# A change to a kernel

A Trainium2 kernel in Tile for eight cores. Each change is traced through the code before it is run; then its result is given, and at the end why.

## The inputs

From the reference program:

~~~python
kernel_name = 'mk_seq_preln_d1_jaxref_r2_1cf509'
_drawn_inputs = setup_float32
def setup_float32(seed: int=0):
    np.random.seed(seed)
    _w = jnp.asarray
    def _L0_attn_setup():
        import jax, jax.numpy as jnp
        import numpy as np
        key = jax.random.key(0)
        ks = jax.random.split(key, 5)
        B, S, D = (2, 1024, 512)
        scale = 0.02
        return {'x': jax.random.normal(ks[0], (B, S, D), dtype=jnp.float32), 'q_proj_weight': jax.random.normal(ks[1], (D, D), dtype=jnp.float32) * scale, 'k_proj_weight': jax.random.normal(ks[2], (D, D), dtype=jnp.float32) * scale, 'v_proj_weight': jax.random.normal(ks[3], (D, D), dtype=jnp.float32) * scale, 'o_proj_weight': jax.random.normal(ks[4], (D, D), dtype=jnp.float32) * scale}
    _L0_attn_in = _L0_attn_setup()
    def _L0_ffn_setup():
        import jax, jax.numpy as jnp
        import numpy as np
        FP8_MAX = 448.0
        def quant_fp8(x):
            amax = jnp.max(jnp.abs(x)).astype(jnp.float32)
            scale = jnp.minimum(FP8_MAX / jnp.maximum(amax, 1e-12), FP8_MAX)
            x_fp8 = jnp.clip(x * scale, -FP8_MAX, FP8_MAX).astype(jnp.float8_e4m3fn)
            return (x_fp8, 1.0 / scale)
        key = jax.random.key(0)
        k1, k2, k3 = jax.random.split(key, 3)
        B, S, IN, OUT = (4, 4096, 512, 512)
        input = jax.random.normal(k1, (B, S, IN), dtype=jnp.float32)
        bound = 1.0 / np.sqrt(IN)
        weight = jax.random.uniform(k2, (OUT, IN), dtype=jnp.float32, minval=-bound, maxval=bound)
        bias = jax.random.uniform(k3, (OUT,), dtype=jnp.float32, minval=-bound, maxval=bound)
        return {'input': input, 'weight': weight, 'bias': bias}
    _L0_ffn_in = _L0_ffn_setup()
    _d = {'L0_attn_x': _L0_attn_in['x'], 'L0_attn_q_proj_weight': _L0_attn_in['q_proj_weight'], 'L0_attn_k_proj_weight': _L0_attn_in['k_proj_weight'], 'L0_attn_v_proj_weight': _L0_attn_in['v_proj_weight'], 'L0_attn_o_proj_weight': _L0_attn_in['o_proj_weight'], 'L0_ffn_weight': _L0_ffn_in['weight'], 'L0_ffn_bias': _L0_ffn_in['bias']}
    _x0 = _d['L0_attn_x']
    _d['L0_attn_x'] = jax.random.normal(jax.random.fold_in(jax.random.key(0), 1), (8, 1024, 512), dtype=_x0.dtype)
    del _x0
    return _d
def setup_float32(seed=0):
    import zlib
    import numpy as np
    out = dict(_drawn_inputs(seed))
    spreads = {}
    factors = {'L0_attn_q_proj_weight': 8.0,
     'L0_attn_k_proj_weight': 8.0,
     'L0_attn_v_proj_weight': 2.849,
     'L0_attn_o_proj_weight': 2.816,
     'L0_ffn_bias': 4.124}
    for name, (base, spread) in spreads.items():
        noise = np.random.default_rng([zlib.crc32(name.encode()), seed]).standard_normal(out[name].shape)
        drawn = base * np.exp(spread * noise) if base else spread * noise
        out[name] = jnp.asarray(drawn.astype(out[name].dtype))
    for name, factor in factors.items():
        out[name] = (out[name] * factor).astype(out[name].dtype)
    return out
def setup_inputs():
    return {k: jnp.asarray(v).astype(jnp.bfloat16) for k, v in setup_float32(0).items()}
~~~

## The kernel

This version passes the check below.

~~~python
import functools
from contextlib import ExitStack
import ml_dtypes
import numpy as np
import concourse.bass as bass
from concourse import mybir
from concourse.libnrt import (
    PhysicalAddress,
    get_dma_mask_from_physical,
    logical_to_physical_core_id,
)
F32 = mybir.dt.float32
BF16 = mybir.dt.bfloat16
U16 = mybir.dt.uint16
ALU = mybir.AluOpType
ACTF = mybir.ActivationFunctionType
AX = mybir.AxisListType
GROUPS = [list(range(8))]
NODE = 128
HEADS = 16
HD = 32
SCALE = float(HD) ** -0.5
OFFSET = 65.0 / SCALE
def input_shard_spec():
    return {"L0_attn_x": (("core_a", "core_b", "hbm"), None, None)}
@functools.cache
def _route(node_id_4, phys):
    phys_of = [logical_to_physical_core_id(lg, node_id_4, trn_type="TRN2") for lg in range(NODE)]
    lg = phys_of.index(phys)
    root = phys_of[lg - lg % 8]
    return lg % 8, root, get_dma_mask_from_physical(phys, root)
def kernel(tc, ins, outs):
    nc = tc.nc
    x_d = ins["L0_attn_x"]
    w_d = {
        "q": ins["L0_attn_q_proj_weight"],
        "k": ins["L0_attn_k_proj_weight"],
        "v": ins["L0_attn_v_proj_weight"],
        "o": ins["L0_attn_o_proj_weight"],
        "f": ins["L0_ffn_weight"],
    }
    b_d = ins["L0_ffn_bias"]
    out = outs[0]
    with (
        tc.tile_pool(name="const", bufs=1) as const,
        tc.tile_pool(name="big", bufs=1) as big,
        tc.tile_pool(name="work", bufs=3) as work,
        tc.tile_pool(name="ptile", bufs=12) as ptile,
        tc.tile_pool(name="ps", bufs=5, space=bass.MemoryType.PSUM) as ps,
        tc.tile_pool(name="pbg", bufs=2, space=bass.MemoryType.PSUM) as pbg,
        tc.tile_pool(name="pav", bufs=1, space=bass.MemoryType.PSUM) as pav,
        ExitStack() as early_stack,
    ):
        early = early_stack.enter_context(tc.tile_pool(name="early", bufs=1))
        def inline(arr, name):
            d = nc.inline_tensor(arr.astype(ml_dtypes.bfloat16), name=f"{name}_c")
            t = const.tile([128, 128], BF16, name=name)
            return t, d
        low = np.tril(np.ones((128, 128), bool))
        ident, ident_d = inline(np.eye(128), "ident")
        tri, tri_d = inline(np.where(low, 0.0, -1e30), "tri")
        triT, triT_d = inline(np.where(low.T, 0.0, -1e30), "triT")
        identf_d = nc.inline_tensor(np.eye(128, dtype=np.float32), name="identf_c")
        identf = const.tile([128, 128], F32, name="identf")
        biasb = const.tile([128, 512], BF16, name="biasb")
        xs = early.tile([128, 8, 512], BF16, name="xs")
        x_r = x_d[0].rearrange("(t p) d -> p t d", p=128)
        wn = {nm: early.tile([128, 4, 512], BF16, name=f"wn_{nm}") for nm in "qkvof"}
        def load_w(nm):
            nc.sync.dma_start(out=wn[nm][:], in_=w_d[nm].rearrange("(c p) d -> p c d", p=128))
        for t in range(4):
            nc.sync.dma_start(out=xs[:, t], in_=x_r[:, t])
        nc.sync.dma_start(out=ident[:], in_=ident_d[:])
        load_w("q")
        load_w("k")
        nc.sync.dma_start(out=tri[:], in_=tri_d[:])
        nc.sync.dma_start(out=triT[:], in_=triT_d[:])
        load_w("v")
        nc.sync.dma_start(out=xs[:, 4:8], in_=x_r[:, 4:8])
        load_w("o")
        load_w("f")
        nc.sync.dma_start(out=identf[:], in_=identf_d[:])
        nc.sync.dma_start(out=biasb[:], in_=b_d[:].partition_broadcast(128))
        ones = const.tile([128, 128], BF16, name="ones")
        nc.vector.memset(ones[:], 1.0)
        onesf = const.tile([1, 128], F32, name="onesf")
        nc.vector.memset(onesf[:], 1.0)
        eps = const.tile([128, 1], F32, name="eps")
        nc.vector.memset(eps[:], 1e-5)
        nc.scalar.preload_act_table_set("natural_log_exp_and_others")
        xnT = early.tile([128, 4, 1024], BF16, name="xnT")
        wT = {nm: (big if nm == "f" else early).tile([128, 4, 512], BF16, name=f"wT_{nm}") for nm in "qkvof"}
        qT = early.tile([128, 4, 1024], BF16, name="qT")
        kT = early.tile([128, 4, 1024], BF16, name="kT")
        va = early.tile([128, 8, HEADS, 34], BF16, name="va")
        nc.vector.memset(va[:, :, :, 32:33], 1.0)
        x2 = big.tile([128, 8, 512], F32, name="x2")
        hT = big.tile([128, 4, 1024], BF16, name="hT")
        amax = const.tile([128, 8], F32, name="amax")
        nmq = [const.tile([128, 4, 4, 32], BF16, name=f"nmq{i}") for i in range(2)]
        for i in range(2):
            nc.vector.memset(nmq[i][:], 0.0)
        flip = [0]
        def copy(out_ap, in_ap, eng=None):
            if eng is None:
                flip[0] ^= 1
                eng = "v" if flip[0] else "s"
            if eng == "v":
                nc.vector.tensor_copy(out=out_ap, in_=in_ap)
            else:
                nc.scalar.copy(out=out_ap, in_=in_ap)
        def bg_f32(name):
            return pbg.tile([128, 512], F32, name=name, tag="bg")
        def bg_b16(name):
            return pbg.tile([128, 8, 128], BF16, name=name, tag="bg")
        def stats(src):
            st = work.tile([128, 6], F32, name="st")
            nc.vector.bn_stats(out=st[:], in_=src)
            mv = work.tile([128, 2], F32, name="mv")
            nc.vector.bn_aggr(out=mv[:], in_=st[:])
            ln = work.tile([128, 1], F32, name="ln")
            nc.scalar.activation(ln[:], mv[:, 1:2], ACTF.Ln, bias=eps[:])
            rs = work.tile([128, 1], F32, name="rs")
            nc.scalar.activation(rs[:], ln[:], ACTF.Exp, scale=-0.5)
            return mv, rs
        def layernorm(dst, src):
            mv, rs = stats(src)
            nc.vector.tensor_scalar(
                out=dst, in0=src, scalar1=mv[:, 0:1], scalar2=rs[:], op0=ALU.subtract, op1=ALU.mult
            )
        def transpose_w(nm, src, half, eng):
            p = bg_b16("pw")
            for j in range(8):
                dc, kc = 2 * half + j // 4, j % 4
                nc.tensor.transpose(p[:, j], src[:, kc, dc * 128 : (dc + 1) * 128], ident[:])
            copy(wT[nm][:, 2 * half : 2 * half + 2].rearrange("p a (c k) -> p (a c) k", c=4), p[:], eng)
        def xn_tile(t, eng):
            xn = work.tile([128, 512], BF16, name="xn")
            layernorm(xn[:], xs[:, t])
            p = bg_b16("px")
            for dc in range(4):
                nc.tensor.transpose(p[:, dc], xn[:, dc * 128 : (dc + 1) * 128], ident[:])
            copy(xnT[:, :, t * 128 : (t + 1) * 128], p[:, 0:4], eng)
        def proj_qk(nm, g, c, eng):
            p = bg_f32("pqk")
            for dc in range(4):
                nc.tensor.matmul(
                    p[:],
                    wT[nm][:, dc, g * 128 : (g + 1) * 128],
                    xnT[:, dc, c * 512 : (c + 1) * 512],
                    start=dc == 0,
                    stop=dc == 3,
                )
            copy((qT if nm == "q" else kT)[:, g, c * 512 : (c + 1) * 512], p[:], eng)
        def proj_v(t, eng):
            p = bg_f32("pv")
            for dc in range(4):
                nc.tensor.matmul(
                    p[:], xnT[:, dc, t * 128 : (t + 1) * 128], wT["v"][:, dc], start=dc == 0, stop=dc == 3
                )
            copy(va[:, t, :, 0:32], p[:].rearrange("p (h e) -> p h e", h=HEADS), eng)
        negs = {}
        NS = 64
        kd = []
        for g in range(4):
            kd.append(early.tile([128, 4, 128], BF16, name=f"kd{g}"))
            nc.gpsimd.memset(kd[g][:], 0.0)
        def spread_k(g):
            for j in range(4):
                r = 32 * j
                nc.gpsimd.tensor_copy(out=kd[g][r : r + 32, j], in_=kT[r : r + 32, g, 0:128])
        def standin_max(g, c):
            nm = nmq[g % 2]
            for half in range(2):
                p = bg_f32("pst")
                for i in range(2):
                    q0 = c * 512 + (2 * half + i) * 128
                    nc.tensor.matmul(
                        p[:, 4 * i * NS : 4 * (i + 1) * NS],
                        qT[:, g, q0 : q0 + 128],
                        kd[g][:, :, 0:NS],
                        start=i == 0,
                        stop=i == 1,
                        skip_group_check=True,
                    )
                mx = work.tile([128, 2, 4], F32, name="mx")
                nc.vector.tensor_reduce(
                    out=mx[:], in_=p[:].rearrange("p (b h k) -> p b h k", h=4, b=2), axis=AX.X, op=ALU.max
                )
                lo = 1 if c == 0 and half == 0 else 0
                nc.vector.tensor_scalar(
                    out=nm[:, 2 * half + lo : 2 * half + 2, :, 0],
                    in0=mx[:, lo:2],
                    scalar1=-1.0,
                    scalar2=-OFFSET,
                    op0=ALU.mult,
                    op1=ALU.add,
                )
        def standin_first(g):
            nm = nmq[g % 2]
            p = bg_f32("pst")
            nc.tensor.matmul(p[:], qT[:, g, 0:128], kd[g][:].rearrange("p h k -> p (h k)"), start=True, stop=True)
            p3 = p[:].rearrange("p (h k) -> p h k", h=4)
            nc.vector.tensor_tensor(
                out=p3, in0=p3, in1=tri[:].unsqueeze(1).to_broadcast([128, 4, 128]), op=ALU.add
            )
            mx = work.tile([128, 4], F32, name="mx0")
            nc.vector.tensor_reduce(out=mx[:], in_=p3, axis=AX.X, op=ALU.max)
            nc.vector.tensor_scalar(out=nm[:, 0, :, 0], in0=mx[:], scalar1=-1.0, scalar2=None, op0=ALU.mult)
        def standin_t(g, c, eng):
            nm = nmq[g % 2]
            pt = bg_b16("ptn")
            for qb in range(4):
                nc.tensor.transpose(pt[:, qb], nm[:, qb].rearrange("p h e -> p (h e)"), ident[:])
            negT = work.tile([128, 512], BF16, name="negT")
            copy(negT[:], pt[:, 0:4].rearrange("p a b -> p (a b)"), eng)
            negs[(g, c)] = negT
        avs = {}
        attn_cs = {}
        rinv = const.tile([128, 4, 4, 8], F32, name="rinv")
        def scores(g, c, kp):
            negT = negs[(g, c // 2)]
            n0 = (c % 2) * 256
            diag = kp == c
            w = 384 if diag else 512
            sp = [ps.tile([128, 512], F32, name="s", tag="s") for j in range(4)]
            for i in range(2):
                lo = 128 if diag and i else 0
                for j in range(4):
                    r = 32 * j
                    nc.tensor.matmul(
                        sp[j][:, 256 * i : 256 * (i + 1) - lo],
                        kT[r : r + 32, g, (2 * kp + i) * 128 : (2 * kp + i + 1) * 128],
                        qT[r : r + 32, g, c * 256 + lo : (c + 1) * 256],
                        start=i == 0,
                        stop=False,
                        skip_group_check=True,
                    )
            if diag:
                for i in range(2):
                    for j in range(4):
                        r = 32 * j
                        nc.tensor.matmul(
                            sp[j][:, 256 * i : 256 + 128 * i],
                            ones[r : r + 32, :],
                            negT[r : r + 32, n0 + 128 * i : n0 + 256],
                            start=False,
                            stop=False,
                            skip_group_check=True,
                        )
                for j in range(4):
                    nc.tensor.matmul(
                        sp[j][:].rearrange("p (a b) -> p a b", a=2)[:, :, 0:128],
                        ident[:],
                        triT[:].unsqueeze(1).to_broadcast([128, 2, 128]),
                        start=False,
                        stop=True,
                        skip_group_check=True,
                    )
            else:
                for j in range(4):
                    r = 32 * j
                    nc.tensor.matmul(
                        sp[j][:].rearrange("p (a b) -> p a b", a=2),
                        ones[r : r + 32, :],
                        negT[r : r + 32, n0 : n0 + 256].unsqueeze(1).to_broadcast([32, 2, 256]),
                        start=False,
                        stop=True,
                        skip_group_check=True,
                    )
            pts = []
            for j in range(4):
                pt = ptile.tile([128, 512], BF16, name="pt")
                nc.scalar.activation(pt[:, 0:w], sp[j][:, 0:w], ACTF.Exp, scale=SCALE)
                pts.append(pt)
            return pts
        def av(g, c, kp, pts):
            diag = kp == c
            if kp == 0:
                avs[(g, c)] = pav.tile([128, 2, 4, 33], F32, name="av")
            acc = avs[(g, c)]
            for j in range(4):
                for i in range(2):
                    for qb in range(2):
                        if diag and i and not qb:
                            continue
                        o = 256 if diag and i else 256 * i + 128 * qb
                        nc.tensor.matmul(
                            acc[:, qb, j],
                            pts[j][:, o : o + 128],
                            va[:, 2 * kp + i, 4 * g + j, 0:33],
                            start=kp == 0 and j == 0 and i == 0 and qb == 0,
                            stop=diag and j == 3 and i == 1,
                            skip_group_check=True,
                        )
            if not diag:
                return
            rl = rinv[:, c, g].rearrange("p (b h) -> p b h", b=2)
            nc.vector.reciprocal(out=rl, in_=acc[:, :, :, 32])
            b0 = 2 * (c % 2)
            nc.vector.tensor_tensor(
                out=attn_cs[c // 2][:, b0 : b0 + 2, g * 128 : (g + 1) * 128].rearrange("p b (h e) -> p b h e", h=4),
                in0=acc[:, :, :, 0:32],
                in1=rl.unsqueeze(3).to_broadcast([128, 2, 4, 32]),
                op=ALU.mult,
            )
        def post_a(c, qb, eng):
            t = 4 * c + qb
            p = bg_b16("pat")
            for dc in range(4):
                nc.tensor.transpose(p[:, dc], attn_cs[c][:, qb, dc * 128 : (dc + 1) * 128], ident[:])
            aT = work.tile([128, 4, 128], BF16, name="aT")
            copy(aT[:], p[:, 0:4], eng)
            po = bg_f32("po")
            for dc in range(4):
                nc.tensor.matmul(po[:], aT[:, dc], wT["o"][:, dc], start=dc == 0, stop=dc == 3)
            nc.vector.tensor_tensor(out=x2[:, t], in0=po[:], in1=xs[:, t], op=ALU.add)
        h16s = {}
        def post_b(c, qb):
            t = 4 * c + qb
            h32 = work.tile([128, 512], F32, name="h32")
            layernorm(h32[:], x2[:, t])
            h16 = work.tile([128, 512], BF16, name="h16")
            nc.gpsimd.tensor_copy(out=h16[:], in_=h32[:])
            nc.vector.tensor_reduce(
                out=amax[:, t : t + 1], in_=h32[:], axis=AX.X, op=ALU.max, apply_absolute_value=True
            )
            nc.gpsimd.tensor_tensor(out=x2[:, t], in0=x2[:, t], in1=biasb[:], op=ALU.add)
            h16s[t] = h16
        def post_c(c, qb, eng):
            t = 4 * c + qb
            ph = bg_b16("ph")
            for dc in range(4):
                nc.tensor.transpose(ph[:, dc], h16s[t][:, dc * 128 : (dc + 1) * 128], ident[:])
            copy(hT[:, :, t * 128 : (t + 1) * 128], ph[:, 0:4], eng)
        def part_max(dst, col):
            p = bg_f32("pm")
            nc.tensor.transpose(p[0:1, 0:128], col, identf[:])
            nc.vector.tensor_reduce(out=dst, in_=p[0:1, 0:128], axis=AX.X, op=ALU.max)
        def quant_scale(sc, am):
            a = work.tile([1, 1], F32, name="qa")
            nc.vector.tensor_scalar(out=a[:], in0=am, scalar1=1e-12, scalar2=None, op0=ALU.max)
            nc.vector.reciprocal(out=a[:], in_=a[:])
            nc.vector.tensor_scalar(out=sc[:, 0:1], in0=a[:], scalar1=448.0, scalar2=448.0, op0=ALU.mult, op1=ALU.min)
            nc.vector.reciprocal(out=sc[:, 1:2], in_=sc[:, 0:1])
        def bcast(sc, name):
            p = bg_f32("pb")
            nc.tensor.matmul(p[:, 0:2], onesf[:], sc, start=True, stop=True)
            dst = const.tile([128, 2], F32, name=name)
            nc.vector.tensor_copy(out=dst[:], in_=p[:, 0:2])
            return dst
        def round_e4m3(dst, src, scale, shape):
            y = work.tile(shape, BF16, name="qy", tag=f"qy{shape}")
            nc.vector.tensor_scalar(out=y[:], in0=src, scalar1=scale, scalar2=448.0, op0=ALU.mult, op1=ALU.min)
            m = work.tile(shape, BF16, name="qm", tag=f"qm{shape}")
            nc.vector.tensor_scalar(out=y[:], in0=y[:], scalar1=-448.0, scalar2=None, op0=ALU.max)
            nc.vector.tensor_scalar(
                out=m[:].bitcast(U16), in0=y[:].bitcast(U16), scalar1=0x7F80, scalar2=None, op0=ALU.bitwise_and
            )
            nc.vector.tensor_scalar(
                out=m[:], in0=m[:], scalar1=2.0**-6, scalar2=24.0, op0=ALU.max, op1=ALU.mult
            )
            nc.vector.tensor_tensor(out=y[:], in0=y[:], in1=m[:], op=ALU.add)
            nc.vector.tensor_tensor(out=dst, in0=y[:], in1=m[:], op=ALU.subtract)
        for t in range(4):
            xn_tile(t, "v")
        for nm in "qk":
            for half in range(2):
                transpose_w(nm, wn[nm], half, "sv"[half])
            proj_qk(nm, 0, 0, "s")
        spread_k(0)
        standin_first(0)
        standin_max(0, 0)
        standin_t(0, 0, "v")
        for half in range(2):
            transpose_w("v", wn["v"], half, "sv"[half])
        for t in range(2):
            proj_v(t, "s")
        wsc1 = const.tile([1, 2], F32, name="wsc1")
        wq = early.tile([128, 4, 512], BF16, name="wq")
        wsc = []
        def ffn_w_amax():
            am = work.tile([128, 1], F32, name="am")
            nc.vector.tensor_reduce(
                out=am[:],
                in_=wn["f"][:].rearrange("p a b -> p (a b)"),
                axis=AX.X,
                op=ALU.max,
                apply_absolute_value=True,
            )
            wam = work.tile([1, 1], F32, name="wam")
            part_max(wam[:], am[:])
            quant_scale(wsc1, wam[:])
            wsc.append(bcast(wsc1[:], "wsc"))
        def ffn_w_quant(kc):
            round_e4m3(wq[:, kc], wn["f"][:, kc], wsc[0][:, 0:1], [128, 512])
        P = functools.partial
        bg = {}
        def put(b, *fns):
            bg.setdefault(b, []).extend(fns)
        put(0, P(proj_v, 2, "s"))
        put(1, P(proj_v, 3, "s"))
        for g in range(1, 4):
            b = 3 * (g - 1)
            put(b, P(proj_qk, "q", g, 0, "s"), P(proj_qk, "k", g, 0, "s"), P(spread_k, g))
            put(b + 1, P(standin_first, g), P(standin_max, g, 0))
            put(b + 2, P(standin_t, g, 0, "v"))
        for t in range(4):
            put(3 + t, P(xn_tile, 4 + t, "v"))
        put(9, P(proj_qk, "q", 0, 1, "s"), P(proj_qk, "k", 0, 1, "s"))
        put(10, P(standin_max, 0, 1))
        put(11, P(standin_t, 0, 1, "v"))
        put(12, P(proj_v, 4, "s"))
        put(13, P(proj_v, 5, "s"))
        put(15, P(proj_v, 6, "s"))
        put(16, P(proj_v, 7, "s"))
        put(14, P(transpose_w, "o", wn["o"], 0, "v"))
        put(17, P(transpose_w, "o", wn["o"], 1, "v"))
        for g in range(1, 4):
            b = 12 + 7 * (g - 1)
            put(b + 2, P(proj_qk, "q", g, 1, "v"))
            put(b + 3, P(proj_qk, "k", g, 1, "v"))
            put(b + 4, P(standin_max, g, 1))
            put(b + 5, P(standin_t, g, 1, "v"))
        for qb in range(4):
            put(20 + 3 * qb, P(post_a, 0, qb, "v"))
            put(21 + 3 * qb, P(post_b, 0, qb))
            put(23 + 3 * qb, P(post_c, 0, qb, "v"))
        put(21, ffn_w_amax)
        for kc in range(4):
            put(22 + 2 * kc, P(ffn_w_quant, kc))
        put(31, P(transpose_w, "f", wq, 0, "v"))
        put(34, P(transpose_w, "f", wq, 1, "v"))
        for qb in range(2):
            put(37 + qb, P(post_a, 1, qb, "v"), P(post_b, 1, qb))
        put(39, P(post_c, 1, 0, "v"))
        batches = [
            (g, c, kp) for half in range(2) for g in range(4) for c in (2 * half, 2 * half + 1) for kp in range(c + 1)
        ]
        prev = None
        for i, (g, c, kp) in enumerate(batches):
            if c // 2 not in attn_cs:
                attn_cs[c // 2] = work.tile([128, 4, 512], BF16, name="attn_c", bufs=2)
            cur = scores(g, c, kp)
            for fn in bg.get(i, []):
                fn()
            if prev is not None:
                av(*batches[i - 1], prev)
            prev = cur
        av(*batches[-1], prev)
        for qb in range(2, 4):
            post_a(1, qb, "s")
            post_b(1, qb)
        for qb in range(1, 4):
            post_c(1, qb, "s")
        am1 = work.tile([128, 1], F32, name="am1")
        nc.vector.tensor_reduce(out=am1[:], in_=amax[:], axis=AX.X, op=ALU.max)
        mine = const.tile([1, 1], F32, name="mine")
        part_max(mine[:], am1[:])
        every = const.tile([1, 8, 1], F32, name="every")
        with tc.collective(replica_groups=GROUPS, shared_outs=[every[:]], sems=1) as cc:
            inc = cc.remote_dma_broadcast_einops(
                every[:], mine[:], remote_sem=cc.sems[0], repeat="R p f -> S p R f"
            )
            cc.wait_inc(cc.sems[0], inc, acquire=[every[:]])
        gam = work.tile([1, 1], F32, name="gam")
        nc.vector.tensor_reduce(out=gam[:], in_=every[:].rearrange("p r f -> p (r f)"), axis=AX.X, op=ALU.max)
        xsc1 = const.tile([1, 2], F32, name="xsc1")
        quant_scale(xsc1, gam[:])
        nc.vector.tensor_tensor(out=xsc1[:, 1:2], in0=xsc1[:, 1:2], in1=wsc1[:, 1:2], op=ALU.mult)
        xsc = bcast(xsc1[:], "xsc")
        yo = big.tile([128, 8, 512], BF16, name="yo")
        for t in range(8):
            qx = work.tile([128, 4, 128], BF16, name="qx")
            round_e4m3(qx[:], hT[:, :, t * 128 : (t + 1) * 128], xsc[:, 0:1], [128, 4, 128])
            p = bg_f32("pf")
            for dc in range(4):
                nc.tensor.matmul(p[:], qx[:, dc], wT["f"][:, dc], start=dc == 0, stop=dc == 3)
            nc.vector.scalar_tensor_tensor(
                out=yo[:, t], in0=p[:], scalar=xsc[:, 1:2], in1=x2[:, t], op0=ALU.mult, op1=ALU.add
            )
        early_stack.close()
        late = early_stack.enter_context(tc.tile_pool(name="late", bufs=1))
        NP = 4
        TP = 8 // NP
        gat = [late.tile([128, 7, TP * 512], BF16, name=f"gat{i}") for i in range(NP)]
        o_r = out.rearrange("b (t p) d -> b p t d", p=128)
        with tc.collective(replica_groups=GROUPS, shared_outs=[g_[:] for g_ in gat], sems=NP) as cc:
            for arm in tc.SwitchCoreId([mybir.EngineType.Pool, mybir.EngineType.SP], n=4 * NODE):
                rank, root, mask = _route(arm.node_id_4 & 1, arm.pa.phys)
                if rank == 0:
                    cc.wait_entry_barrier(synchronizes=[])
                    for t in range(0, 8, 2):
                        nc.sync.dma_start(out=o_r[0, :, t : t + 2], in_=yo[:, t : t + 2])
                    for i in range(NP):
                        cc.wait_inc(cc.sems[i], 7 * 8, acquire=[gat[i][:]])
                        for r in range(7):
                            nc.sync.dma_start(
                                out=o_r[r + 1, :, i * TP : (i + 1) * TP],
                                in_=gat[i][:, r].rearrange("p (t d) -> p t d", t=TP),
                            )
                    continue
                pa = PhysicalAddress.from_phys(root)
                half = [e for e in range(16) if mask >> e & 1][:8]
                for i in range(NP):
                    cc.remote_dma(
                        gat[i][:, rank - 1],
                        yo[:, i * TP : (i + 1) * TP].rearrange("p t d -> p (t d)"),
                        remote_sem=cc.sems[i],
                        pid=pa.pnc,
                        routing_id=arm.pa.rid,
                        dma_engine_mask=sum(1 << e for e in half),
                    )
~~~

## The check

Each version is built for the chip and then run in the instruction-level simulator with its race detector on. The run must end, and the outputs must be finite and agree with the reference within bounds. A version can fail by a data race, a semaphore race, a deadlock, NaN or inf, wrong values, a read of memory that it has not written, or a refusal by the build. The simulator fills memory that was never written with NaN and refuses most reads of bytes that still belong to an earlier tile. Tile gives a tile its slot at its first write; tiles of one tag take their slots in the order in which the code first writes them, while other ready work may be reordered; a deadlock over slots is found when the kernel is built.

## Change 1, to the kernel above

~~~diff
--- before.py
+++ after.py
@@ -81,6 +81,8 @@
         load_w("f")
         nc.sync.dma_start(out=identf[:], in_=identf_d[:])
         nc.sync.dma_start(out=biasb[:], in_=b_d[:].partition_broadcast(128))
+        junk = const.tile([128, 512], BF16, name="junk")
+        nc.gpsimd.memset(junk[:], 0.0)
         ones = const.tile([128, 128], BF16, name="ones")
         nc.vector.memset(ones[:], 1.0)
         onesf = const.tile([1, 128], F32, name="onesf")
@@ -96,7 +98,8 @@
         nc.vector.memset(va[:, :, :, 32:33], 1.0)
         x2 = big.tile([128, 8, 512], F32, name="x2")
         hT = big.tile([128, 4, 1024], BF16, name="hT")
-        amax = const.tile([128, 8], F32, name="amax")
+        amax = const.tile([128, 9], F32, name="amax")
+        nc.vector.memset(amax[:, 8:9], 1e-12)
         nmq = [const.tile([128, 4, 4, 32], BF16, name=f"nmq{i}") for i in range(2)]
         for i in range(2):
             nc.vector.memset(nmq[i][:], 0.0)
@@ -169,6 +172,14 @@
             for j in range(4):
                 r = 32 * j
                 nc.gpsimd.tensor_copy(out=kd[g][r : r + 32, j], in_=kT[r : r + 32, g, 0:128])
+        def proj_k_first():
+            p = bg_f32("pqk")
+            for dc in range(4):
+                nc.tensor.matmul(p[:], wT["k"][:, dc, 0:128], xnT[:, dc, 0:512], start=dc == 0, stop=dc == 3)
+            for j in range(4):
+                r = 32 * j
+                copy(kd[0][r : r + 32, j], p[r : r + 32, 0:128], "sv"[j % 2])
+            copy(kT[:, 0, 0:512], p[:], "s")
         def standin_max(g, c):
             nm = nmq[g % 2]
             for half in range(2):
@@ -304,27 +315,43 @@
                 in1=rl.unsqueeze(3).to_broadcast([128, 2, 4, 32]),
                 op=ALU.mult,
             )
-        def post_a(c, qb, eng):
+        aTs = {}
+        pos = {}
+        def post_t(c, qb, eng, dcs=range(4)):
             t = 4 * c + qb
+            if t not in aTs:
+                aTs[t] = work.tile([128, 4, 128], BF16, name="aT")
             p = bg_b16("pat")
-            for dc in range(4):
-                nc.tensor.transpose(p[:, dc], attn_cs[c][:, qb, dc * 128 : (dc + 1) * 128], ident[:])
-            aT = work.tile([128, 4, 128], BF16, name="aT")
-            copy(aT[:], p[:, 0:4], eng)
-            po = bg_f32("po")
-            for dc in range(4):
-                nc.tensor.matmul(po[:], aT[:, dc], wT["o"][:, dc], start=dc == 0, stop=dc == 3)
-            nc.vector.tensor_tensor(out=x2[:, t], in0=po[:], in1=xs[:, t], op=ALU.add)
+            for i, dc in enumerate(dcs):
+                nc.tensor.transpose(p[:, i], attn_cs[c][:, qb, dc * 128 : (dc + 1) * 128], ident[:])
+            copy(aTs[t][:, dcs[0] : dcs[-1] + 1], p[:, 0 : len(dcs)], eng)
+        def post_o(c, qb, dcs=range(4)):
+            t = 4 * c + qb
+            if t not in pos:
+                pos[t] = ps.tile([128, 512], F32, name="s", tag="s") if t >= 6 else bg_f32("po")
+            for dc in dcs:
+                nc.tensor.matmul(pos[t][:], aTs[t][:, dc], wT["o"][:, dc], start=dc == 0, stop=dc == 3)
+        def post_x(c, qb):
+            t = 4 * c + qb
+            nc.vector.tensor_tensor(out=x2[:, t], in0=pos[t][:], in1=xs[:, t], op=ALU.add)
         h16s = {}
-        def post_b(c, qb):
+        def post_b(c, qb, last=False):
             t = 4 * c + qb
             h32 = work.tile([128, 512], F32, name="h32")
-            layernorm(h32[:], x2[:, t])
+            if last:
+                mv, rs = stats(x2[:, t])
+                nb = work.tile([128, 1], F32, name="nb")
+                nc.vector.scalar_tensor_tensor(
+                    out=nb[:], in0=mv[:, 0:1], scalar=-1.0, in1=rs[:], op0=ALU.mult, op1=ALU.mult
+                )
+                nc.scalar.activation(h32[:], x2[:, t], ACTF.Identity, bias=nb[:], scale=rs[:])
+            else:
+                layernorm(h32[:], x2[:, t])
+            nc.vector.tensor_reduce(
+                out=amax[:, t : t + 1], in_=h32[:], axis=AX.X, op=ALU.max, apply_absolute_value=True
+            )
             h16 = work.tile([128, 512], BF16, name="h16")
             nc.gpsimd.tensor_copy(out=h16[:], in_=h32[:])
-            nc.vector.tensor_reduce(
-                out=amax[:, t : t + 1], in_=h32[:], axis=AX.X, op=ALU.max, apply_absolute_value=True
-            )
             nc.gpsimd.tensor_tensor(out=x2[:, t], in0=x2[:, t], in1=biasb[:], op=ALU.add)
             h16s[t] = h16
         def post_c(c, qb, eng):
@@ -349,31 +376,37 @@
             dst = const.tile([128, 2], F32, name=name)
             nc.vector.tensor_copy(out=dst[:], in_=p[:, 0:2])
             return dst
-        def round_e4m3(dst, src, scale, shape):
+        def round_e4m3(eng, dst, src, scale, shape):
             y = work.tile(shape, BF16, name="qy", tag=f"qy{shape}")
-            nc.vector.tensor_scalar(out=y[:], in0=src, scalar1=scale, scalar2=448.0, op0=ALU.mult, op1=ALU.min)
+            eng.tensor_scalar(out=y[:], in0=src, scalar1=scale, scalar2=448.0, op0=ALU.mult, op1=ALU.min)
             m = work.tile(shape, BF16, name="qm", tag=f"qm{shape}")
-            nc.vector.tensor_scalar(out=y[:], in0=y[:], scalar1=-448.0, scalar2=None, op0=ALU.max)
+            eng.tensor_scalar(out=y[:], in0=y[:], scalar1=-448.0, scalar2=None, op0=ALU.max)
             nc.vector.tensor_scalar(
                 out=m[:].bitcast(U16), in0=y[:].bitcast(U16), scalar1=0x7F80, scalar2=None, op0=ALU.bitwise_and
             )
-            nc.vector.tensor_scalar(
-                out=m[:], in0=m[:], scalar1=2.0**-6, scalar2=24.0, op0=ALU.max, op1=ALU.mult
-            )
-            nc.vector.tensor_tensor(out=y[:], in0=y[:], in1=m[:], op=ALU.add)
-            nc.vector.tensor_tensor(out=dst, in0=y[:], in1=m[:], op=ALU.subtract)
+            eng.tensor_scalar(out=m[:], in0=m[:], scalar1=2.0**-6, scalar2=24.0, op0=ALU.max, op1=ALU.mult)
+            eng.tensor_tensor(out=y[:], in0=y[:], in1=m[:], op=ALU.add)
+            eng.tensor_tensor(out=dst, in0=y[:], in1=m[:], op=ALU.subtract)
+        def warm(n):
+            p = bg_f32("pw")
+            for _ in range(n):
+                nc.tensor.matmul(p[:], junk[:, 0:128], junk[:], start=True, stop=True, skip_group_check=True)
+        order = ExitStack()
+        order.enter_context(tc.manual_schedule(engines={mybir.EngineType.PE}))
+        warm(9)
         for t in range(4):
             xn_tile(t, "v")
-        for nm in "qk":
-            for half in range(2):
-                transpose_w(nm, wn[nm], half, "sv"[half])
-            proj_qk(nm, 0, 0, "s")
-        spread_k(0)
+        for half in range(2):
+            transpose_w("q", wn["q"], half, "sv"[half])
+        proj_qk("q", 0, 0, "s")
+        for half in range(2):
+            transpose_w("k", wn["k"], half, "sv"[half])
+        proj_k_first()
+        transpose_w("v", wn["v"], 0, "s")
         standin_first(0)
         standin_max(0, 0)
+        transpose_w("v", wn["v"], 1, "s")
         standin_t(0, 0, "v")
-        for half in range(2):
-            transpose_w("v", wn["v"], half, "sv"[half])
         for t in range(2):
             proj_v(t, "s")
         wsc1 = const.tile([1, 2], F32, name="wsc1")
@@ -393,7 +426,7 @@
             quant_scale(wsc1, wam[:])
             wsc.append(bcast(wsc1[:], "wsc"))
         def ffn_w_quant(kc):
-            round_e4m3(wq[:, kc], wn["f"][:, kc], wsc[0][:, 0:1], [128, 512])
+            round_e4m3(nc.gpsimd, wq[:, kc], wn["f"][:, kc], wsc[0][:, 0:1], [128, 512])
         P = functools.partial
         bg = {}
         def put(b, *fns):
@@ -410,11 +443,9 @@
         put(9, P(proj_qk, "q", 0, 1, "s"), P(proj_qk, "k", 0, 1, "s"))
         put(10, P(standin_max, 0, 1))
         put(11, P(standin_t, 0, 1, "v"))
-        put(12, P(proj_v, 4, "s"))
-        put(13, P(proj_v, 5, "s"))
-        put(15, P(proj_v, 6, "s"))
-        put(16, P(proj_v, 7, "s"))
-        put(14, P(transpose_w, "o", wn["o"], 0, "v"))
+        for t in range(4):
+            put(12 + t, P(proj_v, 4 + t, "v"))
+        put(16, P(transpose_w, "o", wn["o"], 0, "v"))
         put(17, P(transpose_w, "o", wn["o"], 1, "v"))
         for g in range(1, 4):
             b = 12 + 7 * (g - 1)
@@ -423,17 +454,19 @@
             put(b + 4, P(standin_max, g, 1))
             put(b + 5, P(standin_t, g, 1, "v"))
         for qb in range(4):
-            put(20 + 3 * qb, P(post_a, 0, qb, "v"))
-            put(21 + 3 * qb, P(post_b, 0, qb))
-            put(23 + 3 * qb, P(post_c, 0, qb, "v"))
-        put(21, ffn_w_amax)
+            b = 19 + 4 * qb
+            put(b, P(post_t, 0, qb, "v"))
+            put(b + 1, P(post_o, 0, qb), P(post_x, 0, qb))
+            put(b + 2, P(post_b, 0, qb))
+            put(b + 4, P(post_c, 0, qb, "v"))
+        put(20, ffn_w_amax)
         for kc in range(4):
-            put(22 + 2 * kc, P(ffn_w_quant, kc))
-        put(31, P(transpose_w, "f", wq, 0, "v"))
-        put(34, P(transpose_w, "f", wq, 1, "v"))
-        for qb in range(2):
-            put(37 + qb, P(post_a, 1, qb, "v"), P(post_b, 1, qb))
-        put(39, P(post_c, 1, 0, "v"))
+            put(21 + kc, P(ffn_w_quant, kc))
+        put(34, P(transpose_w, "f", wq, 0, "v"))
+        put(35, P(transpose_w, "f", wq, 1, "v"))
+        put(37, P(post_t, 1, 0, "v"), P(post_t, 1, 1, "v"))
+        put(38, P(post_o, 1, 0), P(post_x, 1, 0), P(post_b, 1, 0))
+        put(39, P(post_o, 1, 1), P(post_x, 1, 1), P(post_b, 1, 1))
         batches = [
             (g, c, kp) for half in range(2) for g in range(4) for c in (2 * half, 2 * half + 1) for kp in range(c + 1)
         ]
@@ -442,16 +475,23 @@
             if c // 2 not in attn_cs:
                 attn_cs[c // 2] = work.tile([128, 4, 512], BF16, name="attn_c", bufs=2)
             cur = scores(g, c, kp)
+            if prev is not None:
+                av(*batches[i - 1], prev)
             for fn in bg.get(i, []):
                 fn()
-            if prev is not None:
-                av(*batches[i - 1], prev)
             prev = cur
+        for qb in (2, 3):
+            post_t(1, qb, "v", range(3))
+        for qb in (2, 3):
+            post_o(1, qb, range(3))
         av(*batches[-1], prev)
-        for qb in range(2, 4):
-            post_a(1, qb, "s")
-            post_b(1, qb)
-        for qb in range(1, 4):
+        for qb in (2, 3):
+            post_t(1, qb, "v" if qb == 2 else "s", range(3, 4))
+        for qb in (2, 3):
+            post_o(1, qb, range(3, 4))
+            post_x(1, qb)
+            post_b(1, qb, True)
+        for qb in range(4):
             post_c(1, qb, "s")
         am1 = work.tile([128, 1], F32, name="am1")
         nc.vector.tensor_reduce(out=am1[:], in_=amax[:], axis=AX.X, op=ALU.max)
@@ -463,42 +503,57 @@
                 every[:], mine[:], remote_sem=cc.sems[0], repeat="R p f -> S p R f"
             )
             cc.wait_inc(cc.sems[0], inc, acquire=[every[:]])
-        gam = work.tile([1, 1], F32, name="gam")
-        nc.vector.tensor_reduce(out=gam[:], in_=every[:].rearrange("p r f -> p (r f)"), axis=AX.X, op=ALU.max)
-        xsc1 = const.tile([1, 2], F32, name="xsc1")
-        quant_scale(xsc1, gam[:])
-        nc.vector.tensor_tensor(out=xsc1[:, 1:2], in0=xsc1[:, 1:2], in1=wsc1[:, 1:2], op=ALU.mult)
-        xsc = bcast(xsc1[:], "xsc")
+        warm(6)
+        pg = bg_f32("pg")
+        nc.tensor.matmul(pg[:, 0:8], onesf[:], every[:].rearrange("p r f -> p (r f)"), start=True, stop=True)
+        xsc = const.tile([128, 2], F32, name="xsc")
+        gam = const.tile([128, 1], F32, name="gam")
+        nc.vector.tensor_reduce(out=gam[:], in_=pg[:, 0:8], axis=AX.X, op=ALU.max)
+        nc.vector.reciprocal(out=gam[:], in_=gam[:])
+        nc.vector.tensor_scalar(
+            out=xsc[:, 0:1], in0=gam[:], scalar1=448.0, scalar2=448.0, op0=ALU.mult, op1=ALU.min
+        )
+        order.enter_context(tc.manual_schedule(engines={mybir.EngineType.DVE}))
         yo = big.tile([128, 8, 512], BF16, name="yo")
-        for t in range(8):
+        pfs = {}
+        def ffn_q(t):
             qx = work.tile([128, 4, 128], BF16, name="qx")
-            round_e4m3(qx[:], hT[:, :, t * 128 : (t + 1) * 128], xsc[:, 0:1], [128, 4, 128])
-            p = bg_f32("pf")
+            round_e4m3(nc.vector, qx[:], hT[:, :, t * 128 : (t + 1) * 128], xsc[:, 0:1], [128, 4, 128])
+            pfs[t] = bg_f32("pf")
             for dc in range(4):
-                nc.tensor.matmul(p[:], qx[:, dc], wT["f"][:, dc], start=dc == 0, stop=dc == 3)
+                nc.tensor.matmul(pfs[t][:], qx[:, dc], wT["f"][:, dc], start=dc == 0, stop=dc == 3)
+        def ffn_y(t):
             nc.vector.scalar_tensor_tensor(
-                out=yo[:, t], in0=p[:], scalar=xsc[:, 1:2], in1=x2[:, t], op0=ALU.mult, op1=ALU.add
-            )
+                out=yo[:, t], in0=pfs[t][:], scalar=xsc[:, 1:2], in1=x2[:, t], op0=ALU.mult, op1=ALU.add
+            )
+        ffn_q(0)
+        nc.vector.reciprocal(out=xsc[:, 1:2], in_=xsc[:, 0:1])
+        nc.vector.tensor_tensor(out=xsc[:, 1:2], in0=xsc[:, 1:2], in1=wsc[0][:, 1:2], op=ALU.mult)
+        for t in range(1, 8):
+            ffn_q(t)
+            ffn_y(t - 1)
+        ffn_y(7)
+        order.close()
         early_stack.close()
         late = early_stack.enter_context(tc.tile_pool(name="late", bufs=1))
-        NP = 4
+        NP = 8
         TP = 8 // NP
         gat = [late.tile([128, 7, TP * 512], BF16, name=f"gat{i}") for i in range(NP)]
-        o_r = out.rearrange("b (t p) d -> b p t d", p=128)
+        o_r = out.rearrange("b (t p) d -> p b t d", p=128)
         with tc.collective(replica_groups=GROUPS, shared_outs=[g_[:] for g_ in gat], sems=NP) as cc:
             for arm in tc.SwitchCoreId([mybir.EngineType.Pool, mybir.EngineType.SP], n=4 * NODE):
                 rank, root, mask = _route(arm.node_id_4 & 1, arm.pa.phys)
                 if rank == 0:
                     cc.wait_entry_barrier(synchronizes=[])
-                    for t in range(0, 8, 2):
-                        nc.sync.dma_start(out=o_r[0, :, t : t + 2], in_=yo[:, t : t + 2])
                     for i in range(NP):
+                        nc.sync.dma_start(
+                            out=o_r[:, 0, i * TP : (i + 1) * TP], in_=yo[:, i * TP : (i + 1) * TP]
+                        )
                         cc.wait_inc(cc.sems[i], 7 * 8, acquire=[gat[i][:]])
-                        for r in range(7):
-                            nc.sync.dma_start(
-                                out=o_r[r + 1, :, i * TP : (i + 1) * TP],
-                                in_=gat[i][:, r].rearrange("p (t d) -> p t d", t=TP),
-                            )
+                        nc.sync.dma_start(
+                            out=o_r[:, 1:8, i * TP : (i + 1) * TP],
+                            in_=gat[i][:].rearrange("p r (t d) -> p r t d", t=TP),
+                        )
                     continue
                 pa = PhysicalAddress.from_phys(root)
                 half = [e for e in range(16) if mask >> e & 1][:8]
~~~

### Trace

1. The hunks, in order.
 - `junk` [128,512] BF16 in `const`, memset by gpsimd.
 - `amax` grows to 9 columns; column 8 is memset to 1e-12.
 - `proj_k_first`: one `bg` tile, writes `kd[0]` and `kT[:, 0, 0:512]`; `spread_k(0)` is gone.
 - `post_a` is split into `post_t` (tag `bg`, `aT`), `post_o` (`bg`, or `ps` tag `s` for t >= 6) and `post_x`.
 - `post_b` gains a ScalarE normalise; the `amax` reduce moves ahead of the `h16` copy.
 - `round_e4m3` takes an engine; FFN weight rounding goes to gpsimd.
 - `warm`, `manual_schedule` for PE and later DVE; prologue reordered.
 - `bg` batch indices move; `av` runs before the background functions; new tail.
 - Global scale is broadcast first (`pg`, `gam`, `xsc`); `ffn_q`/`ffn_y` are staggered.
 - `NP` 4 to 8, `o_r` becomes p b t d, and output DMAs are merged.

2. `junk` and `amax`. `warm` reads `junk[:, 0:128]` and `junk[:]`, both written by the one memset. Each matmul has `start=True` and writes 512 fp32, one bank; nobody reads the result. Columns 0..7 of `amax` are written by `post_b` for t=0..7 and column 8 by the memset, so `in_=amax[:]` reads nothing unwritten. The 1e-12 floor formerly in `quant_scale` now enters through column 8.

3. `proj_k_first`. Does every byte of `kd[0]` have a writer? The gpsimd memset covers all of it; the loop writes `kd[0][r : r + 32, j]`, r = 0, 32, 64, 96, from the same partitions of `p`, 128 columns: the block `spread_k` took from `kT`. Engines are Scalar and Vector, which may read PSUM. They alternate on one bank, and the Trainium skill's PSUM page makes simultaneous access to a bank and quadrant an error. The two engines' block copies lie in different quadrants; the final `copy(kT...)` is on Scalar over all quadrants and could meet Vector's j=1,3 copies. Tile serializes two engines on one bank within a tensor, so this closes.

4. Background indices. There are 12 + 28 = 40 batches; `av(i-1)` now precedes the functions of batch i.
 - First: batch 2 is (0,1,1), keys 2 and 3; `proj_v` 2 and 3 run at 0 and 1, `av` at 3.
 - Middle: batch 14 is (0,2,2), tiles 4 and 5, made at 12 and 13, `av` at 15. Batch 18 is (0,3,3), tiles 6 and 7, made at 14 and 15, `av` at 19.
 - `post_t(0,0)` at 19 needs batches 0, 3, 6 and 9, the last `av` at 10. `wT["o"]` is made at 16 and 17, `post_o` runs at 20.
 - `ffn_w_amax` at 20 appends `wsc[0]`, read from 21. `wq` is complete after 24 and transposed at 34, 35.
 - Last: g=3, c=2 ends at batch 35, `av` at 36; `post_t(1,0)` and `(1,1)` are at 37.

5. Split tail. `post_t(1, qb, "v", range(3))` for qb 2, 3 reads columns 0:384, heads of g 0..2, whose c=3 diagonals are batches 18, 25, 32: written. Column block 3 comes only from `av(*batches[-1], prev)`, and `range(3, 4)` is transposed after it. `dcs[0] : dcs[-1] + 1` gives 0:3, then 3:4, and `p[:, 0:1]`, so shapes match. `pos[6]` and `pos[7]` start at dc 0 and add dc 1, 2, 3; could another `start` clear their bits in between? Each is a whole-bank `s` tile, while `av` and `post_t` write the `pav` and `pbg` banks. This closes.

6. Slots under a fixed PE order. Program order is feasible wherever a slot's old tile has no accessor later than the new tile's first write.
 - `bg`, 2 slots: each helper drains its tile before the next pair. In the FFN, pf0 and pf1 are live; `ffn_y(0)` precedes `ffn_q(2)`.
 - `s`, 5 slots: four per batch, all released by Exp; `pos[6]`, `pos[7]` come after the last scores.
 - `aT`, 3 slots: tiles 4, 5, 6, then 7 takes that of 4, whose reader `post_o(1,0)` is at 38.
 - `pav`, 1 slot: each accumulator ends at its diagonal before the next begins.
 - PSUM total is 5 + 2 + 1 = 8 banks, unchanged.

7. `h16` breaks that rule. `post_b` for t = 4, 5 is at 38, 39, then 6, 7 in the tail, and `for qb in range(4): post_c(1, qb, "s")` comes after all four: four live tiles, `work` has 3. Does the write of tile 7 wait for something that waits on it? The copy into tile 7 is on gpsimd, which is not under the manual order. It waits for the transposes of tile 4 in `post_c(1, 0)`. Ahead of those on PE stand only `post_o(1,2)` and `post_o(1,3)`, needing `aT`; `ph` needs a `bg` slot, freed by the `pat` copies. None needs tile 7. So PE reaches `post_c(1,0)`, tile 4 is released, the copy runs, and `post_c(1,3)` follows later on PE. Even a strict gpsimd order would hold behind it the bias add for t=7 and later gpsimd work, none of which `post_c(1,0)` needs. No cycle.

8. The other `post_b` changes. `h32` tile 7 takes the slot of 4, whose readers are a DVE reduce and the gpsimd copy of tile 4, neither blocked. `nb` = -mean*rs, so Identity gives (x - mean)*rs, the same value. Both [128,1] operands are written first, and the ScalarE page lists identity among functions with tables.

9. gpsimd rounding. Operands are `wn["f"]`, `y`, `m`, `wq`, `wsc[0]`, all SBUF, so the no-PSUM rule holds. The bitwise step stays on Vector. Ops and dtypes are the same, and the bf16 `y` and `m` steps remain.

10. Global scale. `pg[:, 0:8]` = ones [1,128] transposed times `every` [1,8]: each partition gets the eight maxima. Reduce, reciprocal, times 448, min 448 matches `quant_scale`. `ffn_q(0)` reads only column 0 of `xsc`; column 1 is written before `ffn_y(0)` and multiplied by `wsc[0][:, 1:2]`, the broadcast of `wsc1`. The DVE order is ffn_q(t), ffn_y(t-1), with matmuls of t-1 already ahead on PE: no cycle.

11. Output. TP = 1; `gat[i]` is [128,7,512], eight of 7 KiB, the same 56 KiB. Each sender's [128,512] goes to `rank - 1`; 7 senders times 8 engines meet `7 * 8` on a semaphore per i. `o_r[:, 1:8, i : i + 1]` is [128,7,1,512], as is the rearranged `gat[i]`; `yo` tile i goes to row 0. For i=0 and i=7, rows t*128+p agree with the old layout. Each read of `gat[i]` follows its acquiring wait. `warm` waits for the memset of `junk` and, at `warm(6)`, for a `bg` slot; neither waits for `warm`.

12. Weighing. The internals of `manual_schedule`, including its nesting, are not printed, so no fault rests on them. The riskiest new access is the fourth live `h16` tile, closed by `post_c(1, qb, "s")` for qb 0, which depends on nothing behind tile 7. No fault was found; the forecast is a pass.

Verdict before the run: it passes the check (chance of passing: 85 in 100).

### Result

The version passed the check.

## Why change 1 passed

A near version deadlocked:

~~~text
concourse.bass_interp.DeadlockException: Deadlock detected!
Tile pat_2725 (needed by I-2726, InstMatmult from kernel.py::326) is waiting for a slot of tag 'bg' of pool 'pbg' (bufs=2); all of that tag's slots are held by po_2703, po_2707.
If the tiles on a line above must be live at the same time, raise bufs= for their tag or give some of them another tag.
Core 0, ins I-2727, InstTensorCopy from kernel.py::112 deadlocked waiting for instruction I-2726, InstMatmult from kernel.py::326 to complete in instruction I-2727
Core 0, ins I-2729, InstMatmult from kernel.py::326 deadlocked waiting for instruction I-2726, InstMatmult from kernel.py::326 to start in instruction I-2729
[cut]
~~~

From that version to this one:

~~~diff
--- before.py
+++ after.py
@@ -329,5 +329,5 @@
             t = 4 * c + qb
             if t not in pos:
-                pos[t] = bg_f32("po")
+                pos[t] = ps.tile([128, 512], F32, name="s", tag="s") if t >= 6 else bg_f32("po")
             for dc in dcs:
                 nc.tensor.matmul(pos[t][:], aTs[t][:, dc], wT["o"][:, dc], start=dc == 0, stop=dc == 3)
~~~

The place most likely to break was the split tail. `post_o(1, qb, range(3))` opens `pos[6]` and `pos[7]`, and neither is drained until `post_x`. `post_x` needs the fourth matmul, from `post_o(1, qb, range(3, 4))`. That reads `aTs[t][:, 3]`, which comes from a `pat` tile made by `post_t(1, qb, ..., range(3, 4))` between the two halves. So two partial sums stay live while two more `bg` tiles must be written.

The line that keeps it right is `ps.tile([128, 512], F32, name="s", tag="s") if t >= 6 else bg_f32("po")`. Tag `s` has 5 slots, and their older users are score tiles released by `Exp` activations that need neither `pos` tile. Both `bg` slots stay free for `pat`.

With `bg_f32("po")` for every t, the message shows the cycle: `pat_2725`, needed by I-2726, waits for tag `bg`, whose two slots "are held by po_2703, po_2707". Those two are t=6 and t=7. The numbers leave room for three matmuls after each, and then for the 12 matmuls and two Vector instructions of the last `av`, which end just before `pat_2725`. `po_2703` could be released only after its last matmul, which needs the copy I-2727, and that copy waits for I-2726. `po_2707` needs the copy of the second `pat` tile, whose transpose I-2729 waits for I-2726 to start.

The rule, from the message and the code: tiles that must be live together need that many slots of their tag. The build found the cycle, so that version gave no program for a chip.

The trace in hindsight. The forecast was right. Steps 5 and 6 decided it: whole-bank `s` tiles, with "four per batch, all released by Exp". They do not say that the undrained `pos[6]` and `pos[7]` would fill both `bg` slots, and step 12 ranked the fourth `h16` tile above this place.

Step 7 is false in "Ahead of those on PE stand only `post_o(1,2)` and `post_o(1,3)`": the last `av` matmuls and the `post_t(1, 2)` and `post_t(1, 3)` transposes also stand ahead. None of them reads `h16` tile 7, so its conclusion holds.

The pass settles the doubt about nested `manual_schedule` for the build and the simulator.

To carry over. When an accumulation is split so that its tile stays open across another step that feeds it, count the open tiles and that step's tiles against `bufs` of their shared tag, or check that they have different tags.
